# A change to a kernel

A Trainium2 kernel in raw Bass for eight cores. Each change is traced through the code before it is run; then its result is given, and at the end why.

## The inputs

The reference program's inputs, by name, type and shape, before any split over the cores:

~~~text
L0_attn_x: float32 [8, 2048, 1024]
L0_attn_ln_g: float32 [1024]
L0_attn_ln_b: float32 [1024]
L0_attn_Wx: float32 [1024, 1024]
L0_attn_Ww: float32 [1024, 1024]
L0_attn_bw: float32 [1024]
L0_attn_Wk: float32 [1024, 1024]
L0_attn_Wv: float32 [1024, 1024]
L0_attn_Wr: float32 [1024, 1024]
L0_attn_Wo: float32 [1024, 1024]
L0_ffn_ln_gamma: float32 [1024]
L0_ffn_ln_beta: float32 [1024]
L0_ffn_fc1_q: int32 [1024, 4096]
L0_ffn_fc1_scales: float32 [8, 4096]
L0_ffn_fc1_bias: float32 [4096]
L0_ffn_fc2_q: int32 [4096, 1024]
L0_ffn_fc2_scales: float32 [32, 1024]
L0_ffn_fc2_bias: float32 [1024]
~~~

## The kernel

This version passes the check below. Parts that the changes do not touch are left out, as marked.

~~~python
import itertools
import numpy as np
import ml_dtypes
from contextlib import ExitStack
import concourse.bass as bass
import concourse.mybir as mybir
from concourse.bass_utils import run_bass_kernel_spmd
F32 = mybir.dt.float32
F16 = mybir.dt.float16
BF16 = mybir.dt.bfloat16
I32 = mybir.dt.int32
AF = mybir.ActivationFunctionType
ALU = mybir.AluOpType
D = 1024
NH = 16
L = 128
W = 32
NSUB = 4
EPS = 1e-5
KSL = 8
T = 2048
NCH = T // L
K1_C = 64
R_C = 192
DEL_C = 320
EPS_C = 321
ES_C = 322
NE = 324
EST = 324
def build_constants():
    ind = np.triu(np.ones((L, L), np.float32))
    U = np.zeros((L, NE), np.float32)
    for h in range(2):
        ref = ind[:, 64 * h + 31]
        for s in range(64 * (h + 1)):
            U[:, K1_C * h + s] = ind[:, s] - ref
        for t in range(64 * h, 64 * (h + 1)):
            U[:, R_C + t] = ref - ind[:, t]
        U[:, ES_C + h] = -ref
    U[:, DEL_C] = -ind[:, 127]
    U[:, EPS_C] = ind[:, 95] - ind[:, 127]
    msk = (np.arange(L)[:, None] <= np.arange(L)[None, :]).astype(np.float32)
    return dict(c_U=U.astype(np.float16), c_MSK=msk.astype(ml_dtypes.bfloat16))
PRE = [("K", i) for i in range(8)] + [("Z", i) for i in range(2)] + [("R", i) for i in range(2)]
def slot_fill(s):
    p = s // 2 + 1
    if s == 0:
        return [[("R", 3)], [("R", 4)], [("R", 5)], [("V", 0), ("V", 1)], [("Z", 2)], [("Z", 3)],
                [], []]
    blks = [("V", 2 * s), ("V", 2 * s + 1)]
    if 0 < s and s + 1 < NCH:
        blks += [("Z", 2 * s + 2), ("Z", 2 * s + 3)]
    if s == 1:
        blks += [("R", 6), ("R", 7)]
    if 1 < s and p < NCH // 2:
        blks += [("K" if s % 2 == 0 else "R", 4 * p + j) for j in range(4)]
    return [blks[i:i + 1] for i in range(8)]
FILL = [slot_fill(s) for s in range(NCH)]
NF = 4
for _i in range(NF):
    FILL[NCH - 1][3 + _i] = [("F", _i)]
LEAD = [[("O", 2 * s - 2), ("O", 2 * s - 1)] if s else [("R", 2)] for s in range(NCH)]
ORDER = list(PRE)
for _s in range(NCH):
    ORDER += LEAD[_s]
    ORDER += [blk for pt in FILL[_s] for blk in pt]
ORDER += [("O", 2 * NCH - 2), ("O", 2 * NCH - 1)]
BLK_N = {blk: n for n, blk in enumerate(ORDER)}
NPB = 4
NW0 = 27
DQ_T = list(range(16, 62)) + list(range(16)) + [62, 63]
NST, NDQ = 46, 64
XT = [[s + 4] if s + 4 < NCH else [] for s in range(NCH)]
DQ_N = [0, 2] + [4] * 11 + [6, 4, 6]
DQ = [list(range(sum(DQ_N[:s]), sum(DQ_N[:s + 1]))) for s in range(NCH)]
def build():
    nc = bass.Bass("TRN2", target_bir_lowering=False,
                   dynamic_dma_scratch_size=2048)
    ctx = ExitStack()
    def din(name, shape, dt=F32):
        return nc.dram_tensor(name, shape, dt, kind="ExternalInput").ap()
    x = din("x", [T, D])
    cols = din("cols", [128, 128])
    bw = din("bw", [D])
    WxT, Ww = din("WxT", [D, D]), din("Ww", [D, D])
    Wk, Wv, Wr, Wo = (din(n, [D, D]) for n in ("Wk", "Wv", "Wr", "Wo"))
    q1, s1 = din("q1", [D, 4096], I32), din("s1", [8, 4096])
    q2, s2, b2f = din("q2", [4096, D], I32), din("s2", [32, D]), din("b2f", [D])
    c_U = din("c_U", [L, NE], F16)
    c_MSK = din("c_MSK", [L, 128], BF16)
    out = nc.dram_tensor("out", [T, D], F32, kind="ExternalOutput").ap()
    def dram(name, shape, dt):
        return nc.dram_tensor(name, shape, dt, kind="Internal").ap()
    u_d = dram("u_d", [T, D], F32)
    xn2_d = dram("xn2_d", [T, D], BF16)
    w1_d = dram("w1_d", [128, 32 * D], BF16)
    w2_d = dram("w2_d", [128, 32 * D], BF16)
    s1b_d = dram("s1b_d", [8, 4096], BF16)
    s2b_d = dram("s2b_d", [32, D], BF16)
    ARENA = (nc.sbuf_bytes_remaining - 64) & ~31
    arena = nc.alloc_sbuf_tensor("arena", [128, ARENA], mybir.dt.uint8)
    abase = nc.lookup_mloc(arena).addr
    at = [abase]
    def sb(name, shape, dt):
        o = at[0]
        at[0] = (o + int(np.prod(shape[1:])) * mybir.dt.size(dt) + 31) & ~31
        assert at[0] <= abase + ARENA, (name, at[0] - abase)
        return nc.alloc_sbuf_tensor_at(name, shape, dt, offset=o)
    colt = sb("colt", [128, 128], F32)
    gcol, bcol, g2col, b2col = (colt[:, KSL * i:KSL * (i + 1)] for i in range(4))
    b1col = colt[:, 32:64]
    idn = colt[:, 64:128].bitcast(BF16)
    m3c = sb("m3c", [128, 4 * NCH], F32)
    bn1, bn2, bn3 = (sb(f"bn{i}", [128, 12], F32) for i in (1, 2, 3))
    mv1 = [sb(f"mv1{i}", [128, 4], F32) for i in range(2)]
    rs1 = [sb(f"rs1{i}", [128, 2], F32) for i in range(2)]
    mv2 = [sb(f"mv2{i}", [128, 4], F32) for i in range(2)]
    mv3 = [sb(f"mv3{i}", [128, 4], F32) for i in range(2)]
    rs2 = [sb(f"rs2{i}", [128, 1], F32) for i in range(2)]
    nm3 = [sb(f"nm3{i}", [128, 1], F32) for i in range(2)]
    bnst = sb("bnst", [128, 2 * 12], F32)
    mv = sb("mv", [128, 2 * 2], F32)
    rs = sb("rs", [128, 2 * 4], F32)
    nhalf = sb("nhalf", [128, 2], F32)
    cU = sb("cU", [128, NE], F16)
    msk = sb("msk", [128, 128], BF16)
    bwrow = sb("bwrow", [128, D + 128], BF16)
    ones = bwrow[0:1, D:D + 128]
# ... lines 129 to 133 left out
    for i in range(2):
        vtm.append(sb(f"vtm{i}", [128, D], BF16))
        Eb.append(sb(f"Eb{i}", [128, KSL, EST], BF16))
    ktil = sb("ktil", [128, KSL, 64], BF16)
    kt3 = sb("kt3", [128, KSL, 128], BF16)
# ... lines 139 to 146 left out
    xn_fm[2] = sb("xn_fm2", [128, KSL, 256], BF16)
    xn_fm[0] = sb("xn_fm0", [128, KSL, 256], BF16)
    dbase = at[0]
    xb = [sb(f"xb{i}", [128, D], F32) for i in range(2)]
    zs = [sb(f"zs{i}", [128, 512], F32) for i in range(2)]
    rz = [sb(f"rz{i}", [128, 512], F32) for i in range(1)]
    xn_tm = sb("xn_tm", [128, D], BF16)
    kfm = [sb(f"kfm{i}", [128, KSL, 256], BF16) for i in range(2)]
    rfm = [sb(f"rfm{i}", [128, KSL, 256], BF16) for i in range(2)]
    spb = [sb(f"spb{i}", [128, D], F16) for i in range(2)]
    khtm = sb("khtm", [128, D], BF16)
    S = [sb(f"S{i}", [128, 512], BF16) for i in range(2)]
    Sd = sb("Sd", [128, 512], F32)
    Sa = sb("Sa", [128, 512], F32)
    yfm = [sb(f"yfm{i}", [128, D], BF16) for i in range(2)]
    dqw = [sb(f"dqw{i}", [128, D], BF16) for i in range(2)]
    wO = sb("wO", [128, KSL * D], BF16)
    dend = at[0]
    qbase = at[0]
    dqi = [sb(f"dqi{i}", [128, D], I32) for i in range(3)]
    obase = at[0]
    sc1 = sb("sc1", [128, 4 * D], BF16)
    rbase = at[0]
    xr = [sb(f"xr{i}", [128, D], F32) for i in range(3)]
    xn2b = [sb(f"xn2b{i}", [128, D], BF16) for i in range(2)]
    NRA, NRB = 6, 6
    at[0] = ebase
    wsa = [sb(f"wsa{i}", [128, D], F32) for i in range(NRA)]
    assert at[0] <= eend
    at[0] = qbase
    wsb = [sb(f"wsb{i}", [128, D], F32) for i in range(3)]
    at[0] = rbase
    wsb += [sb(f"wsb{i + 3}", [128, D], F32) for i in range(3)]
    xq = [nc.alloc_sbuf_tensor_at(f"xq{i}", [128, D], F32, offset=nc.lookup_mloc(rfm[i]).addr)
          for i in range(2)]
    at[0] = wbase
    fw1 = sb("fw1", [128, 32 * D], BF16)
    assert at[0] == hbase
    fh = sb("fh", [128, 32 * 512], BF16)
    assert at[0] <= xbase
    at[0] = xbase
    fxn2 = [sb("fxn20", [128, KSL * 512], BF16)]
    assert at[0] == dbase
    fw2 = sb("fw2", [128, 32 * D], BF16)
    fu = [sb("fu0", [128, D], F32)]
    assert at[0] <= dend
    at[0] = qbase
    fxn2.append(sb("fxn21", [128, KSL * 512], BF16))
    b2h = sb("b2h", [128, D], F32)
    assert at[0] == obase
    fo = [sb(f"fo{i}", [128, D], F32) for i in range(2)]
    assert at[0] == rbase
    ft = [sb(f"ft{i}", [128, D], F32) for i in range(2)]
    fu += [sb(f"fu{i}", [128, D], F32) for i in range(1, 3)]
    up = nc.alloc_psum_tensor("up", [128, 1024], F32).ap()
    op = nc.alloc_psum_tensor("op", [128, 512], F32).ap()
    pb = [nc.alloc_psum_tensor(f"pb{i}", [128, 512], F32).ap() for i in range(NPB)]
    tb = nc.alloc_psum_tensor("tb", [128, 512], F32).ap()
    tbb = tb.bitcast(BF16)
    mbanks = [up[:, 0:512], up[:, 512:1024], op, tb] + pb
    f1b = [up[:, 0:512], up[:, 512:1024], op]
    def sem(name):
        return ctx.enter_context(nc.semaphore(name))
    d_c0, d_const, d_bw, d_scl = sem("d_c0"), sem("d_const"), sem("d_bw"), sem("d_scl")
    d_wa = [sem(f"d_wa{i}") for i in range(NRA)]
    d_wb = [sem(f"d_wb{i}") for i in range(NRB)]
    s_init, s_bw = sem("s_init"), sem("s_bw")
    s_ck, s_cw, s_cp = sem("s_ck"), sem("s_cw"), sem("s_cp")
    s_Mmm, s_Mev = sem("s_Mmm"), sem("s_Mev")
    d_x = [sem("d_x0"), sem("d_x1")]
    d_xq = [sem("d_xq0"), sem("d_xq1")]
    s_b1, s_v1, s_p1, s_xn, s_tx, s_xnf = (sem("s_b1"), sem("s_v1"), sem("s_p1"),
                                           sem("s_xn"), sem("s_tx"), sem("s_xnf"))
    s_mm = {kd: sem(f"s_mm{kd}") for kd in "ZKRVO"}
    s_za, s_ze, s_zl, s_sp = sem("s_za"), sem("s_ze"), sem("s_zl"), sem("s_sp")
    s_re, s_rl, s_r, s_k, s_v = sem("s_re"), sem("s_rl"), sem("s_r"), sem("s_k"), sem("s_v")
    s_Emm, s_E, s_kt, s_rt, s_r0 = (sem("s_Emm"), sem("s_E"), sem("s_kt"), sem("s_rt"),
                                    sem("s_r0"))
    s_P, s_pe, s_PV, s_y = sem("s_P"), sem("s_pe"), sem("s_PV"), sem("s_y")
    s_sa, s_Sa, s_Sd, s_S = sem("s_sa"), sem("s_Sa"), sem("s_Sd"), sem("s_S")
    d_xt, d_kh = sem("d_xt"), sem("d_kh")
    d_xr = [sem(f"d_xr{i}") for i in range(3)]
    d_u = [sem(f"d_u{i}") for i in range(3)]
    d_n = [sem("d_n0"), sem("d_n1")]
    s_b2, s_v2, s_p2, s_u, s_b3, s_v3, s_p3 = (sem("s_b2"), sem("s_v2"), sem("s_p2"), sem("s_u"),
                                               sem("s_b3"), sem("s_v3"), sem("s_p3"))
    s_x2 = sem("s_x2")
    d_dqi = [sem(f"d_dqi{i}") for i in range(3)]
    d_sc = sem("d_sc")
    d_dqw = [sem("d_dqw0"), sem("d_dqw1")]
    s_dq = sem("s_dq")
    d_w1 = [sem(f"d_w1{i}") for i in range(4)]
    d_w2 = [sem(f"d_w2{i}") for i in range(6)]
    d_b2 = sem("d_b2")
    d_fx = [sem(f"d_fx{i}") for i in range(2)]
    d_mi = [sem(f"d_mi{j}") for j in range(3)]
    d_o = [sem("d_o0"), sem("d_o1")]
    s_b2h, s_fx, s_f1, s_silu, s_f2 = (sem("s_b2h"), sem("s_fx"), sem("s_f1"),
                                       sem("s_silu"), sem("s_f2"))
    s_xp, s_t, s_bn, s_mv, s_rs = sem("s_xp"), sem("s_t"), sem("s_bn"), sem("s_mv"), sem("s_rs")
    s_id, s_out = sem("s_id"), sem("s_out")
    s_free = {"Z": s_sp, "K": s_k, "R": s_re, "V": s_v, "O": s_u, "F": s_silu}
    s_mm["F"] = s_f1
    def tx_bank(c):
        return op.bitcast(BF16) if c in (1, 3) else tbb
    def x_home(c):
        if c in (2, 3):
            return xq[c - 2], 1, d_xq[c - 2]
        return xb[c % 2], (c // 2 if c >= 4 else 1), d_x[c % 2]
    def sync_prog(e):
        def x_load(c):
            dst, _, done = x_home(c)
            if c >= 4:
                e.wait_ge(s_xn, 1 + (c - 4) if c < 6 else c - 1)
            e.dma_start(out=dst[:, :], in_=x[L * c:L * (c + 1), :]).then_inc(done, 16)
        def wk_load(n):
            if n >= NRA:
                e.wait_ge(s_ck, n - NRA + 1)
            e.dma_start(out=wsa[n % NRA][:, :],
                        in_=Wk[128 * n:128 * (n + 1), :]).then_inc(d_wa[n % NRA], 16)
        def ww_load(n):
            h, j = n // 4, n % 4
            r = 8 + n
            if r - NRA < 8:
                e.wait_ge(s_ck, r - NRA + 1)
            else:
                e.wait_ge(s_cw, r - NRA - 7)
            e.dma_start(out=wsa[r % NRA][:, :].rearrange("q (a f) -> q a f", a=2),
                        in_=Ww[256 * j:256 * (j + 1), 512 * h:512 * (h + 1)].rearrange(
                            "(a q) f -> q a f", q=128)).then_inc(d_wa[r % NRA], 16)
        def wb_load(n):
            if n >= NRB:
                e.wait_ge(s_cp, n - NRB + 1)
            src = (WxT, Wr, Wv, Wo)[n // 8]
            e.dma_start(out=wsb[n % NRB][:, :],
                        in_=src[128 * (n % 8):128 * (n % 8 + 1), :]).then_inc(d_wb[n % NRB], 16)
# ... lines 283 to 349 left out
    def xr_load(e, s):
        if s >= 3:
            e.wait_ge(d_u[s % 3], 16 * (s // 3))
        e.dma_start(out=xr[s % 3][:, :],
                    in_=x[L * s:L * (s + 1), :]).then_inc(d_xr[s % 3], 16)
    def xn_transpose(e, c):
        p, t0 = c // 2, 128 * (c % 2)
        e.wait_ge(s_xn, c + 1)
        if p >= 3:
            e.wait_ge(s_mm["V"], 4 * (p - 2))
        e.dma_start_transpose(out=xn_fm[p % 3][:, :, t0:t0 + 128],
                              in_=xn_tm[:, :]).then_inc(d_xt, 16)
    def k_transpose(e, c):
        e.wait_ge(s_kt, 4 * (c + 1))
        if c:
            e.wait_ge(s_sa, c)
        e.dma_start_transpose(out=khtm[:, :].rearrange("q (k f) -> q k f", k=KSL),
                              in_=kt3[:, :, :].rearrange("q k t -> q (k t)")).then_inc(d_kh, 16)
    def attn_stores(e, c):
        e.wait_ge(s_u, 2 * (c + 1))
        e.dma_start(out=u_d[L * c:L * (c + 1), :], in_=xr[c % 3][:, :]).then_inc(d_u[c % 3], 16)
        e.wait_ge(s_x2, c + 1)
        e.dma_start(out=xn2_d[L * c:L * (c + 1), :],
                    in_=xn2b[c % 2][:, :]).then_inc(d_n[c % 2], 16)
    def dq_load(e, n):
        t = DQ_T[n]
        if t < 32:
            blk, j = t // 8, t % 8
            src = q1[128 * j:128 * (j + 1), 1024 * blk:1024 * (blk + 1)]
        else:
            src = q2[128 * (t - 32):128 * (t - 31), :]
        e.dma_start(out=dqi[n % 3][:, :], in_=src).then_inc(d_dqi[n % 3], 16)
    def dq_store(e, n):
        t = DQ_T[n]
        e.wait_ge(s_dq, n + 1)
        if n < NST:
            dst = w1_d if t < 32 else w2_d
            e.dma_start(out=dst[:, D * (t % 32):D * (t % 32 + 1)],
                        in_=dqw[n % 2][:, :]).then_inc(d_dqw[n % 2], 16)
        if n + 3 < NDQ:
            dq_load(e, n + 3)
    def fx_load(e, g):
        e.dma_start_transpose(out=fxn2[g % 2][:, :].rearrange("q (k t) -> q k t", k=KSL),
                              in_=xn2_d[512 * g:512 * (g + 1), :]).then_inc(d_fx[g % 2], 16)
    def w1_load(e, b):
        for t in range(2):
            e.wait_ge(d_dqw[t], 16 * 4 * (b - 1))
        e.dma_start(out=fw1[:, 8192 * b:8192 * (b + 1)],
                    in_=w1_d[:, 8192 * b:8192 * (b + 1)]).then_inc(d_w1[b], 16)
    def u_load(e, c):
        e.dma_start(out=fu[c % 3][:, :],
                    in_=u_d[L * c:L * (c + 1), :]).then_inc(d_mi[c % 3], 16)
    def sync_ffn(e):
        e.wait_ge(s_mm["V"], 32)
        w1_load(e, 3)
        attn_stores(e, NCH - 2)
        e.wait_ge(s_sp, 32)
        e.wait_ge(s_r, 32)
        e.wait_ge(d_xt, 16 * (NCH - 5))
# ... lines 409 to 419 left out
        for b in range(3):
            e.wait_ge(d_u[b], 16 * (6 if b == 0 else 5))
        for b in range(2):
            e.wait_ge(d_n[b], 16 * 8)
# ... lines 424 to 446 left out
    def tensor_prog(e):
# ... lines 448 to 450 left out
        e.wait_ge(s_xnf, 2)
        for k in range(KSL):
            e.wait_ge(s_ck, k + 1)
            for m in range(4):
                for q in range(2):
                    f0 = D * k + 128 * (2 * m + q)
                    ins = e.matmul(pb[m][:, 256 * q:256 * (q + 1)], wK[:, f0:f0 + 128],
                                   xn_fm[0][:, k, :], start=(k == 0 and q == 0),
                                   stop=(k == KSL - 1), skip_group_check=True)
                if k == KSL - 1:
                    ins.then_inc(s_mm["K"], 1)
            if k == 2:
                tensor_xT(e, 2)
            if k == 5:
                tensor_xT(e, 3)
        for blk in PRE[4:8]:
            tensor_block(e, blk)
        def m_mul(h, m, k):
            if k == 0:
                if h:
                    e.wait_ge(s_Mev, m + 1)
                elif m == 2:
                    e.wait_ge(s_xnf, 4)
                elif m >= 4:
                    e.wait_ge(s_k, m + 1)
            ins = e.matmul(mbanks[m], wO[:, D * k + 128 * m:D * k + 128 * (m + 1)],
                           wV[:, D * k + 512 * h:D * k + 512 * (h + 1)], start=(k == 0),
                           stop=(k == KSL - 1), skip_group_check=True)
            if k == KSL - 1:
                ins.then_inc(s_Mmm, 1)
        for h in range(2):
            kb = (6, 4)[h]
            for k in range(KSL):
                if h == 0:
                    e.wait_ge(s_cp, k + 1)
                e.wait_ge(s_cw, 4 * h + k // 2 + 1)
                if k < kb:
                    for m in range(8):
                        m_mul(h, m, k)
            for m in range(8):
                for k in range(kb, KSL):
                    m_mul(h, m, k)
        e.wait_ge(s_Mev, 16)
        for blk in PRE[8:]:
            tensor_block(e, blk)
        for s in range(NCH):
            tensor_slot(e, s)
        tensor_ffn(e)
    def tensor_xT(e, c):
        e.wait_ge(s_xn, c + 1)
        if c == 4:
            e.wait_ge(s_Mev, 16)
        if c >= 2:
            e.wait_ge(s_xnf, c - 1)
        for k in range(KSL):
            ins = e.transpose(tx_bank(c)[:, 128 * k:128 * (k + 1)], xn_tm[:, 128 * k:128 * (k + 1)],
                              idn[:, :])
        ins.then_inc(s_tx, 1)
    def tensor_block(e, blk):
        kd, idx = blk
        n = BLK_N[blk]
        bank = pb[n % NPB]
        if n >= NPB:
            pk, pi = ORDER[n - NPB]
            e.wait_ge(s_free[pk], pi + 1)
        if kd == "F":
            tensor_f1(e, 0, idx, bank)
            return
        if kd == "O":
            c, h = idx // 2, idx % 2
            e.wait_ge(s_y, 2 * c + 2)
            if idx == 0:
                e.wait_ge(s_cp, 32)
            for k in range(KSL):
                ins = e.matmul(bank, yfm[c % 2][:, 128 * k:128 * (k + 1)],
                               wO[:, D * k + 512 * h:D * k + 512 * (h + 1)], start=(k == 0),
                               stop=(k == KSL - 1), skip_group_check=True)
        elif kd in "ZV":
            c, h = idx // 2, idx % 2
            w = wM if kd == "Z" else wV
            e.wait_ge(s_xnf, c + 1)
            if kd == "Z" and idx == 0:
                e.wait_ge(s_bw, 2)
            if kd == "V" and idx == 0:
                e.wait_ge(s_cp, 24)
            xs = xn_fm[(c // 2) % 3]
            t0 = 128 * (c % 2)
            for k in range(KSL):
                ins = e.matmul(bank, xs[:, k, t0:t0 + 128],
                               w[:, D * k + 512 * h:D * k + 512 * (h + 1)], start=(k == 0),
                               stop=(k == KSL - 1 and kd == "V"), skip_group_check=True)
            if kd == "Z":
                ins = e.matmul(bank, ones, bwrow[0:1, 512 * h:512 * (h + 1)], start=False,
                               stop=True, skip_group_check=True)
        else:
            p, m = idx // 4, idx % 4
            w = wK if kd == "K" else wR
            e.wait_ge(s_xnf, 2 * p + 2)
            if kd == "R" and idx == 0:
                e.wait_ge(s_cp, 16)
            for q in range(2):
                f0 = 128 * (2 * m + q)
                for k in range(KSL):
                    ins = e.matmul(bank[:, 256 * q:256 * (q + 1)], w[:, D * k + f0:D * k + f0 + 128],
                                   xn_fm[p % 3][:, k, :], start=(k == 0), stop=(k == KSL - 1),
                                   skip_group_check=True)
        ins.then_inc(s_mm[kd], 1)
    def tensor_E(e, c, sl):
        if c == 0 and sl == 0:
            e.wait_ge(d_const, 32)
        if sl < 2:
            if c:
                e.wait_ge(s_pe, 2 * c)
        else:
            e.wait_ge(s_E, 8 * c + sl - 1)
        e.wait_ge(s_sp, 2 * c + 1 + sl // 4)
        e.matmul(up[:, 512 * (sl % 2):512 * (sl % 2) + NE], spb[c % 2][:, 128 * sl:128 * (sl + 1)],
                 cU[:, :], start=True, stop=True, skip_group_check=True).then_inc(s_Emm, 1)
    def tensor_P(e, c, hh):
        e.wait_ge(s_kt, 4 * c + 2 * (hh + 1))
        e.wait_ge(s_rt, 2 * c + hh + 1)
        if hh:
            e.wait_ge(s_pe, 2 * c + 1)
        else:
            e.wait_ge(s_E, 8 * c + 8)
        for i in range(NSUB):
            sr = W * (i + 1)
            kh = ktil if i < 2 else kt3
            for q in range(4):
                sl = 4 * hh + q
                for u in range(2):
                    ins = e.matmul(up[0:sr, 512 * u + 128 * q + 32 * i:512 * u + 128 * q + 32 * i + 32],
                                   kh[64 * u:64 * u + 64, sl, 0:sr],
                                   rtil[64 * u:64 * u + 64, sl, 32 * i:32 * i + 32],
                                   start=True, stop=True, skip_group_check=True)
        ins.then_inc(s_P, 1)
    def tensor_PV(e, c, hh):
        e.wait_ge(s_r0, 2 * c + hh + 1)
        if c or hh:
            e.wait_ge(s_y, 2 * c + hh)
        if c:
            e.wait_ge(s_S, c)
        e.wait_ge(s_v, 2 * c + 2)
        for q in range(4):
            sl = 4 * hh + q
            for u in range(2):
                e.matmul(op[64 * u:64 * u + 64, 128 * q:128 * (q + 1)],
                         S[c % 2][64 * u:64 * u + 64, 64 * sl:64 * (sl + 1)],
                         rt0[64 * u:64 * u + 64, sl, :], start=(q == 0), stop=False,
                         skip_group_check=True)
        e.wait_ge(s_pe, 2 * c + hh + 1)
        for q in range(4):
            sl = 4 * hh + q
            for u in range(2):
                h = 2 * sl + u
                ins = e.matmul(op[64 * u:64 * u + 64, 128 * q:128 * (q + 1)],
                               vtm[c % 2][:, 64 * h:64 * (h + 1)],
                               pev[hh][:, 512 * u + 128 * q:512 * u + 128 * (q + 1)],
                               start=False, stop=(q == 3), skip_group_check=True)
        ins.then_inc(s_PV, 1)
    def tensor_sadd(e, c):
        e.wait_ge(d_kh, 16 * (c + 1))
        if c:
            e.wait_ge(s_S, c)
        else:
            e.wait_ge(s_xnf, 5)
        for h in range(NH):
            ins = e.matmul(tb[64 * (h % 2):64 * (h % 2) + 64, 64 * (h // 2):64 * (h // 2) + 64],
                           khtm[:, 64 * h:64 * (h + 1)], vtm[c % 2][:, 64 * h:64 * (h + 1)],
                           start=True, stop=True, skip_group_check=True)
        ins.then_inc(s_sa, 1)
    def tensor_slot(e, s):
        def fill(i):
            for blk in FILL[s][i]:
                tensor_block(e, blk)
        tensor_E(e, s, 0)
        tensor_E(e, s, 1)
        for blk in LEAD[s]:
            tensor_block(e, blk)
        tensor_E(e, s, 2)
        tensor_E(e, s, 3)
        fill(0)
        tensor_E(e, s, 4)
        tensor_E(e, s, 5)
        fill(1)
        tensor_E(e, s, 6)
        tensor_E(e, s, 7)
        fill(2)
        if s == 0:
            tensor_xT(e, 4)
        fill(3)
        tensor_P(e, s, 0)
        fill(4)
        tensor_PV(e, s, 0)
        tensor_P(e, s, 1)
        fill(5)
        tensor_PV(e, s, 1)
        fill(6)
        if s + 1 < NCH:
            tensor_sadd(e, s)
        fill(7)
    def tensor_f1(e, g, n, bank):
        fx = fxn2[g % 2]
        if g == 0 and n % 8 == 0:
            if n < 16:
                e.wait_ge(s_dq, NST + n + 8)
            else:
                e.wait_ge(d_w1[n // 8], 16)
        for k in range(KSL):
            if n == 0:
                e.wait_ge(s_fx, KSL * g + k + 1)
            c0 = 8192 * (n // 8) + 1024 * k + 128 * (n % 8)
            ins = e.matmul(bank, fw1[:, c0:c0 + 128],
                           fx[:, 512 * k:512 * (k + 1)], start=(k == 0),
                           stop=(k == KSL - 1), skip_group_check=True)
        ins.then_inc(s_f1, 1)
    def tensor_ffn(e):
        e.wait_ge(s_pe, 2 * NCH)
        for g in range(4):
            for n in range(NF if g == 0 else 0, 32):
                N = 32 * g + n
                if N == NF + 2:
                    tensor_block(e, ("O", 2 * NCH - 2))
                    tensor_block(e, ("O", 2 * NCH - 1))
                    e.wait_ge(s_y, 2 * NCH)
# ... lines 676 to 681 left out
            for j in range(4):
                for hf in range(2):
# ... lines 684 to 686 left out
                    for k in range(32):
# ... lines 688 to 691 left out
                        if i == 0 and k >= 30:
                            e.wait_ge(s_dq, NDQ + k - 31)
                        ins = e.matmul(pb[i % 4], fh[:, 512 * k + 128 * j:512 * k + 128 * (j + 1)],
                                       fw2[:, D * k + 512 * hf:D * k + 512 * (hf + 1)],
                                       start=(k == 0), stop=(k == 31), skip_group_check=True)
                    ins.then_inc(s_f2, 1)
    def vector_prog(e):
# ... lines 699 to 701 left out
        vector_ln1(e, 0)
        vector_ln1(e, 1)
        vector_xnf(e, 0)
        vector_xnf(e, 1)
        vector_ln1(e, 2)
        vector_ln1(e, 3)
        vector_xnf(e, 2)
        vector_xnf(e, 3)
        for n in range(8):
            h, j = n // 4, n % 4
            r = 8 + n
            e.wait_ge(d_wa[r % NRA], 16 * (r // NRA + 1))
            e.tensor_copy(out=wV[:, 2 * D * j:2 * D * (j + 1)].rearrange("q (a f) -> q a f", a=2)
                          [:, :, 512 * h:512 * (h + 1)],
                          in_=wsa[r % NRA][:, :].rearrange("q (a f) -> q a f", a=2)).then_inc(s_cw, 1)
        e.wait_ge(d_bw, 32)
        for h in range(2):
            e.tensor_copy(out=bwrow[0:1, 512 * h:512 * (h + 1)],
                          in_=zs[h][0:1, :]).then_inc(s_bw, 1)
        vector_ln1(e, 4)
        for blk in PRE:
            vector_block(e, blk)
        for s in range(NCH):
            vector_slot(e, s)
        vector_ln2(e, NCH - 1)
        vector_u(e, NCH - 1)
        for n in range(NDQ - 2, NDQ):
            vector_dequant(e, n)
        vector_ffn(e)
    def vector_ln1(e, c):
        m = mv1[c % 2]
        xt, n, landed = x_home(c)
        e.wait_ge(landed, 16 * n)
        for h in range(2):
            e.bn_stats(out=bn1[:, 6 * h:6 * h + 6],
                       in_=xt[:, 512 * h:512 * (h + 1)]).then_inc(s_b1, 1)
        e.wait_ge(s_b1, 3 * c + 2)
        if c >= 2:
            e.wait_ge(s_p1, 2 * (c - 1))
        e.bn_aggr(out=m[:, 0:2], in_=bn1[:, :]).then_inc(s_b1, 1)
        e.wait_ge(s_b1, 3 * c + 3)
        e.tensor_scalar(out=m[:, 2:3], in0=m[:, 1:2], scalar1=(1.0 + EPS), scalar2=EPS * EPS,
                        op0=ALU.mult, op1=ALU.add).then_inc(s_v1, 1)
    def vector_xnf(e, c):
        p = c // 2
        t0 = 128 * (c % 2)
        if c < 5:
            e.wait_ge(s_tx, c + 1)
        else:
            e.wait_ge(d_xt, 16 * (c - 4))
        if c == 0:
            e.wait_ge(d_c0, 16)
        for k in range(KSL):
            xf = xn_fm[p % 3][:, k, t0:t0 + 128]
            ins = e.tensor_scalar(out=xf,
                                  in0=tx_bank(c)[:, 128 * k:128 * (k + 1)] if c < 5 else xf, scalar1=gcol[:, k:k + 1],
                                  scalar2=bcol[:, k:k + 1], op0=ALU.mult, op1=ALU.add)
        ins.then_inc(s_xnf, 1)
    def vector_block(e, blk):
        kd, idx = blk
        bank = pb[BLK_N[blk] % NPB]
        c, h = idx // 2, idx % 2
        if kd == "Z":
            e.wait_ge(s_zl, idx + 1)
            if c >= 2:
                e.wait_ge(s_Emm, 8 * (c - 1))
            e.scalar_tensor_tensor(out=spb[c % 2][:, 512 * h:512 * (h + 1)], in0=bank, scalar=0.0,
                                   in1=zs[idx % 2][:, :], op0=ALU.max,
                                   op1=ALU.add).then_inc(s_sp, 1)
    def vector_kt(e, c, hh):
        p, t0 = c // 2, 128 * (c % 2)
        a, b = 4 * hh, 4 * hh + 4
        Ec = Eb[c % 2]
        e.wait_ge(s_E, 8 * c + b)
        e.wait_ge(s_k, 4 * p + 2 * (hh + 1))
        e.wait_ge(s_r, 4 * p + 2 * (hh + 1))
        if c:
            e.wait_ge(s_P, 2 * c - 1 + hh)
            if hh == 0:
                e.wait_ge(d_kh, 16 * c)
                e.wait_ge(s_r0, 2 * c)
        for h, kh in enumerate((ktil, kt3)):
            n = 64 * (h + 1)
            e.tensor_mul(out=kh[:, a:b, :], in0=kfm[p % 2][:, a:b, t0:t0 + n],
                         in1=Ec[:, a:b, K1_C * h:K1_C * h + n]).then_inc(s_kt, 1)
        e.tensor_mul(out=rtil[:, a:b, :], in0=rfm[p % 2][:, a:b, t0:t0 + 128],
                     in1=Ec[:, a:b, R_C:R_C + 128]).then_inc(s_rt, 1)
    def vector_pe(e, c, hh):
        if c == 0 and hh == 0:
            e.wait_ge(d_const, 32)
        e.wait_ge(s_P, 2 * c + hh + 1)
        if c:
            e.wait_ge(s_PV, 2 * c - 1 + hh)
        e.tensor_tensor(out=pev[hh][:, :].rearrange("q (n t) -> q n t", t=128),
                        in0=up.rearrange("q (n t) -> q n t", t=128),
                        in1=msk[:, :].unsqueeze(1).broadcast_to([128, 8, 128]),
                        op=ALU.mult).then_inc(s_pe, 1)
    def vector_state(e, c):
        e.wait_ge(s_sa, c + 1)
        e.tensor_tensor(out=Sa[:, :].rearrange("q (s n) -> q s n", n=64),
                        in0=tb.rearrange("q (s n) -> q s n", n=64),
                        in1=Eb[c % 2][:, :, EPS_C:EPS_C + 1].broadcast_to([128, KSL, 64]),
                        op=ALU.mult).then_inc(s_Sa, 1)
        e.wait_ge(s_Sa, c + 1)
        e.wait_ge(s_Sd, c + 1)
        if c:
            e.wait_ge(s_PV, 2 * c)
        e.tensor_add(out=S[(c + 1) % 2][:, :], in0=Sd[:, :], in1=Sa[:, :]).then_inc(s_S, 1)
    def vector_ln2(e, c):
        m = mv2[c % 2]
        for h in range(2):
            e.wait_ge(s_mm["O"], 2 * c + h + 1)
            e.bn_stats(out=bn2[:, 6 * h:6 * h + 6],
                       in_=pb[BLK_N[("O", 2 * c + h)] % NPB]).then_inc(s_b2, 1)
        e.wait_ge(s_b2, 3 * c + 2)
        if c >= 2:
            e.wait_ge(s_p2, 2 * (c - 1))
        e.bn_aggr(out=m[:, 0:2], in_=bn2[:, :]).then_inc(s_b2, 1)
        e.wait_ge(s_b2, 3 * c + 3)
        e.tensor_scalar_add(out=m[:, 2:3], in0=m[:, 1:2], scalar1=EPS).then_inc(s_v2, 1)
    def vector_u(e, c):
        xu = xr[c % 3]
        e.wait_ge(s_p2, 2 * c + 1)
        e.wait_ge(d_xr[c % 3], 16 * (c // 3 + 1))
        for h in range(2):
            e.scalar_tensor_tensor(out=xu[:, 512 * h:512 * (h + 1)],
                                   in0=pb[BLK_N[("O", 2 * c + h)] % NPB], scalar=rs2[c % 2][:, 0:1],
                                   in1=xu[:, 512 * h:512 * (h + 1)], op0=ALU.mult,
                                   op1=ALU.add).then_inc(s_u, 1)
            e.wait_ge(s_u, 2 * c + h + 1)
            e.bn_stats(out=bn3[:, 6 * h:6 * h + 6],
                       in_=xu[:, 512 * h:512 * (h + 1)]).then_inc(s_b3, 1)
        m = mv3[c % 2]
        e.wait_ge(s_b3, 3 * c + 2)
        if c >= 2:
            e.wait_ge(s_p3, 3 * (c - 1))
        e.bn_aggr(out=m[:, 0:2], in_=bn3[:, :]).then_inc(s_b3, 1)
        e.wait_ge(s_b3, 3 * c + 3)
        e.tensor_scalar_add(out=m[:, 2:3], in0=m[:, 1:2], scalar1=EPS).then_inc(s_v3, 1)
        e.tensor_scalar(out=m[:, 3:4], in0=m[:, 1:2], scalar1=(1.0 + EPS), scalar2=EPS * EPS,
                        op0=ALU.mult, op1=ALU.add).then_inc(s_v3, 1)
    def vector_dequant(e, n):
        b, t = n % 2, DQ_T[n]
        if n == 0:
            e.wait_ge(d_sc, 32)
        e.wait_ge(d_dqi[n % 3], 16 * (n // 3 + 1))
        if n < NST:
            if n >= 2:
                e.wait_ge(d_dqw[b], 16 * (n // 2))
            dst = dqw[b][:, :]
        elif t < 32:
            if t % 8 == 0:
                e.wait_ge(s_mm["KR"[t // 8]], 32)
            dst = fw1[:, D * t:D * (t + 1)]
        else:
            if t == 62:
                e.wait_ge(s_mm["O"], 2 * NCH)
            dst = fw2[:, D * (t - 32):D * (t - 31)]
        scl = sc1[:, D * (t // 8):D * (t // 8 + 1)] if t < 32 else sc2[:, :]
        e.scalar_tensor_tensor(out=dst, in0=dqi[n % 3][:, :], scalar=-128.0, op0=ALU.add,
                               in1=scl, op1=ALU.mult).then_inc(s_dq, 1)
    def vector_slot(e, s):
        dq = iter(DQ[s])
        def fill(i):
            for blk in FILL[s][i]:
                vector_block(e, blk)
        def dequant(n=1):
            for t in itertools.islice(dq, n):
                vector_dequant(e, t)
        if 0 < s and s + 4 < NCH:
            vector_ln1(e, s + 4)
        if s:
            vector_ln2(e, s - 1)
        vector_kt(e, s, 0)
        if s:
            vector_u(e, s - 1)
        vector_kt(e, s, 1)
        if s > 1:
            dequant()
        fill(2)
        vector_pe(e, s, 0)
        for c in XT[s]:
            vector_xnf(e, c)
        if s:
            fill(3)
        fill(4)
        vector_pe(e, s, 1)
        fill(5)
        if s == NCH - 2:
            vector_fx(e, 0)
        dequant(6)
        if s + 1 < NCH:
            vector_state(e, s)
    def vector_fx(e, g):
        e.wait_ge(d_fx[g % 2], 16 * (g // 2 + 1))
        for k in range(KSL):
            sl = fxn2[g % 2][:, 512 * k:512 * (k + 1)]
            e.tensor_scalar(out=sl, in0=sl, scalar1=g2col[:, k:k + 1], scalar2=b2col[:, k:k + 1],
                            op0=ALU.mult, op1=ALU.add).then_inc(s_fx, 1)
    def vector_ffn(e):
        e.wait_ge(d_b2, 16)
        e.tensor_scalar_mul(out=b2h[:, :], in0=b2h[:, :], scalar1=0.5).then_inc(s_b2h, 1)
        for c in range(NCH):
            b, q = c % 2, c % 3
            e.wait_ge(s_xp, 2 * (c + 1))
            for hf in range(2):
                i = 2 * c + hf
                tl = ft[b][:, 512 * hf:512 * (hf + 1)]
                e.wait_ge(s_f2, i + 1)
                e.scalar_tensor_tensor(out=tl, in0=pb[i % 4], scalar=0.5, op0=ALU.mult,
                                       in1=tl, op1=ALU.add).then_inc(s_t, 1)
                e.wait_ge(s_t, i + 1)
                if c >= 2 and hf == 0:
                    e.wait_ge(s_mv, c - 1)
                e.bn_stats(out=bnst[:, 12 * b + 6 * hf:12 * b + 6 * hf + 6],
                           in_=tl).then_inc(s_bn, 1)
            e.wait_ge(s_bn, 2 * (c + 1))
            if c >= 2:
                e.wait_ge(s_rs, 4 * (c - 1))
            e.bn_aggr(out=mv[:, 2 * b:2 * b + 2],
                      in_=bnst[:, 12 * b:12 * (b + 1)]).then_inc(s_mv, 1)
            if c % 4 == 0 and c // 4 + 1 < 4:
                vector_fx(e, c // 4 + 1)
            e.wait_ge(d_mi[q], 16 * (c // 3 + 1))
            for h in range(1 if c < NCH - 1 else 2):
                fs = slice(0, D) if c < NCH - 1 else slice(512 * h, 512 * (h + 1))
                e.wait_ge(s_id, c + 1 + h)
                e.tensor_add(out=fo[b][:, fs], in0=fo[b][:, fs], in1=fu[q][:, fs]).then_inc(s_out, 1)
    def scalar_prog(e):
        e.wait_ge(s_init, 2)
        e.activation(out=nm3[0][:, :], in_=nhalf[:, 0:1], func=AF.Identity)
        for n in range(8):
            e.wait_ge(d_wa[n % NRA], 16 * (n // NRA + 1))
            e.activation(out=wK[:, D * n:D * (n + 1)], in_=wsa[n % NRA][:, :],
                         func=AF.Identity).then_inc(s_ck, 1)
        for blk in PRE[:8]:
            scalar_block(e, blk)
        for m in range(16):
            i, h = m % 8, m // 8
            e.wait_ge(s_Mmm, m + 1)
            e.activation(out=wM[:, D * i + 512 * h:D * i + 512 * (h + 1)], in_=mbanks[m % 8],
                         func=AF.Identity).then_inc(s_Mev, 1)
        for blk in PRE[8:]:
            scalar_block(e, blk)
        for s in range(NCH):
            scalar_slot(e, s)
        scalar_ffn(e)
    def scalar_block(e, blk):
        kd, idx = blk
        bank = pb[BLK_N[blk] % NPB]
        if kd == "F":
            if idx == 0:
                e.wait_ge(d_c0, 16)
                e.wait_ge(s_S, NCH - 1)
                e.wait_ge(s_PV, 2 * NCH - 2)
            e.wait_ge(s_f1, idx + 1)
            e.activation(out=fh[:, 512 * idx:512 * (idx + 1)], in_=bank, func=AF.Silu,
                         bias=b1col[:, idx:idx + 1]).then_inc(s_silu, 1)
        if kd == "Z":
            z = zs[idx % 2]
            e.wait_ge(s_mm["Z"], idx + 1)
            if idx >= 2:
                e.wait_ge(s_sp, idx - 1)
            e.activation(out=z[:, :], in_=bank, func=AF.Abs).then_inc(s_za, 1)
            e.wait_ge(s_za, idx + 1)
            e.activation(out=z[:, :], in_=z[:, :], func=AF.Exp, scale=-1.0).then_inc(s_ze, 1)
            e.wait_ge(s_ze, idx + 1)
            e.activation(out=z[:, :], in_=z[:, :], func=AF.Ln, bias=1.0).then_inc(s_zl, 1)
        elif kd == "K":
            p, m = idx // 4, idx % 4
            e.wait_ge(s_mm["K"], idx + 1)
            if p >= 2:
                e.wait_ge(s_kt, 4 * 2 * (p - 1))
            e.activation(out=kfm[p % 2][:, 2 * m:2 * m + 2, :].rearrange("q s t -> q (s t)"),
                         in_=bank, func=AF.Identity).then_inc(s_k, 1)
        elif kd == "V":
            c, h = idx // 2, idx % 2
            e.wait_ge(s_mm["V"], idx + 1)
            if c >= 2:
                e.wait_ge(s_sa, c - 1)
            e.activation(out=vtm[c % 2][:, 512 * h:512 * (h + 1)], in_=bank,
                         func=AF.Identity).then_inc(s_v, 1)
        elif kd == "R":
            p, m = idx // 4, idx % 4
            e.wait_ge(s_mm["R"], idx + 1)
            if idx:
                e.wait_ge(s_r, idx)
            e.activation(out=rz[0][:, :], in_=bank, func=AF.Exp, scale=-1.0).then_inc(s_re, 1)
            e.wait_ge(s_re, idx + 1)
            e.activation(out=rz[0][:, :], in_=rz[0][:, :], func=AF.Ln, bias=1.0).then_inc(s_rl, 1)
            e.wait_ge(s_rl, idx + 1)
            if p >= 2:
                e.wait_ge(s_rt, 2 * 2 * (p - 1))
            e.activation(out=rfm[p % 2][:, 2 * m:2 * m + 2, :].rearrange("q s t -> q (s t)"),
                         in_=rz[0][:, :], func=AF.Exp, scale=-1.0).then_inc(s_r, 1)
    def scalar_E(e, c, sl):
        e.wait_ge(s_Emm, 8 * c + sl + 1)
        if c >= 2 and sl == 0:
            e.wait_ge(s_S, c - 1)
            e.wait_ge(s_kt, 4 * (c - 1))
            e.wait_ge(s_rt, 2 * (c - 1))
            e.wait_ge(s_r0, 2 * (c - 1))
        e.activation(out=Eb[c % 2][:, sl, 0:NE],
                     in_=up[:, 512 * (sl % 2):512 * (sl % 2) + NE], func=AF.Exp).then_inc(s_E, 1)
    def scalar_y(e, c, hh):
        e.wait_ge(s_PV, 2 * c + hh + 1)
        if c >= 2:
            e.wait_ge(s_mm["O"], 2 * (c - 1))
        e.activation(out=yfm[c % 2][:, 512 * hh:512 * (hh + 1)], in_=op,
                     func=AF.Identity).then_inc(s_y, 1)
    def scalar_x2(e, c):
        e.wait_ge(s_p3, 3 * (c + 1))
        e.wait_ge(s_u, 2 * (c + 1))
        if c >= 2:
            e.wait_ge(d_n[c % 2], 16 * (c // 2))
        e.activation(out=xn2b[c % 2][:, :].rearrange("q (j k r) -> q k j r", j=8, k=8),
                     in_=xr[c % 3][:, :].rearrange("q (k j r) -> q k j r", j=8, k=8),
                     func=AF.Identity, scale=m3c[:, 4 * c + 1:4 * c + 2], bias=nm3[c % 2][:, 0:1]).then_inc(s_x2, 1)
    def scalar_slot(e, s):
        def fill(i):
            for blk in FILL[s][i]:
                scalar_block(e, blk)
        for sl in range(2):
            scalar_E(e, s, sl)
        for blk in LEAD[s]:
            scalar_block(e, blk)
        for sl in range(2, 4):
# ... lines 1029 to 1048 left out
    def scalar_ffn(e):
        for g in range(4):
            for n in range(NF if g == 0 else 0, 32):
                e.wait_ge(s_f1, 32 * g + n + 1)
                if n == 0 and g:
                    e.wait_ge(s_f2, 8 * g)
                if n == NF and g == 0:
                    e.wait_ge(s_PV, 2 * NCH)
                    e.wait_ge(s_r0, 2 * NCH)
                if n == NF + 7 and g == 0:
                    scalar_x2(e, NCH - 1)
                e.activation(out=fh[:, 512 * n:512 * (n + 1)],
                             in_=f1b[(32 * g + n - NF) % 3], func=AF.Silu,
                             bias=b1col[:, n:n + 1]).then_inc(s_silu, 1)
                if n == 4 and g:
                    scalar_out(e, 4 * g - 1)
            for j in range(3):
                scalar_out(e, 4 * g + j)
        scalar_out(e, NCH - 1)
    def scalar_out(e, c):
        b = c % 2
        e.wait_ge(s_rs, 4 * (c + 1))
        if c >= 2:
            e.wait_ge(d_o[b], 16 * (c // 2))
        for h in range(1 if c < NCH - 1 else 2):
            fs = slice(0, D) if c < NCH - 1 else slice(512 * h, 512 * (h + 1))
            e.activation(out=fo[b][:, fs], in_=ft[b][:, fs], func=AF.Identity,
                         scale=rs[:, 4 * b + 1:4 * b + 2],
                         bias=rs[:, 4 * b + 3:4 * b + 4]).then_inc(s_id, 1)
# ... lines 1078 to 1131 left out
    def gpsimd_r0(e, c, hh):
        a, b = 4 * hh, 4 * hh + 4
        e.wait_ge(s_rt, 2 * c + hh + 1)
        if c:
            e.wait_ge(s_PV, 2 * c - 1 + hh)
        e.tensor_tensor(out=rt0[:, a:b, :].rearrange("q s (i t) -> q s i t", t=64),
                        in0=rtil[:, a:b, :].rearrange("q s (i t) -> q s i t", t=64),
                        in1=Eb[c % 2][:, a:b, ES_C:ES_C + 2].unsqueeze(3).broadcast_to(
                            [128, 4, 2, 64]), op=ALU.mult).then_inc(s_r0, 1)
    def gpsimd_ln2(e, c):
        m = mv2[c % 2]
        e.wait_ge(s_v2, c + 1)
        if c >= 2:
            e.wait_ge(s_u, 2 * (c - 1))
        e.tensor_tensor(out=rs2[c % 2][:, :], in0=m[:, 2:3], in1=nhalf[:, 0:1],
                        op=ALU.pow).then_inc(s_p2, 1)
        e.wait_ge(s_p2, 2 * c + 1)
        e.tensor_scalar(out=m3c[:, 4 * c + 3:4 * c + 4], in0=m[:, 0:1], scalar1=rs2[c % 2][:, 0:1],
                        scalar2=-1.0, op0=ALU.mult, op1=ALU.mult).then_inc(s_p2, 1)
    def gpsimd_ln3(e, c):
# ... lines 1152 to 1186 left out
    def gpsimd_pre(e, c):
        b, q = c % 2, c % 3
        e.wait_ge(d_mi[q], 16 * (c // 3 + 1))
        if c >= 2:
            e.wait_ge(s_id, c - 1)
        e.tensor_scalar(out=ft[b][:, :], in0=fu[q][:, :],
                        scalar1=m3c[:, 4 * c:4 * c + 1], scalar2=m3c[:, 4 * c + 2:4 * c + 3],
                        op0=ALU.mult, op1=ALU.add).then_inc(s_xp, 1)
        e.wait_ge(s_xp, 2 * c + 1)
        e.tensor_add(out=ft[b][:, :], in0=ft[b][:, :], in1=b2h[:, :]).then_inc(s_xp, 1)
# ... lines 1197 to 1203 left out
def by_group(v):
    v = np.reshape(v, (8, 8, 16)).transpose(1, 0, 2)
    return np.ascontiguousarray(np.reshape(v, (KSL, 128)).T)
def hidden(a):
    lead = np.shape(a)[:-1]
    a = np.reshape(a, lead + (32, 32, 4))
    return np.ascontiguousarray(np.swapaxes(a, -3, -2)).reshape(lead + (4096,))
# ... lines 1211 to 1239 left out
~~~

## The check

Each version is built for the chip and then run in the instruction-level simulator with its race detector on. The run must end, and the outputs must be finite and agree with the reference within bounds. A version can fail by a data race, a semaphore race, a deadlock, NaN or inf, wrong values, a read of memory that it has not written, or a refusal by the build. The simulator fills memory that was never written with NaN and refuses most reads of bytes that still belong to an earlier tile.

## Change 1, to the kernel above

~~~diff
--- before.py
+++ after.py
@@ -65,7 +65,17 @@
     ORDER += LEAD[_s]
     ORDER += [blk for pt in FILL[_s] for blk in pt]
 ORDER += [("O", 2 * NCH - 2), ("O", 2 * NCH - 1)]
-BLK_N = {blk: n for n, blk in enumerate(ORDER)}
+BANK = {blk: n % 4 for n, blk in enumerate(PRE + LEAD[0] + [b for pt in FILL[0] for b in pt])}
+for _s in range(1, NCH):
+    BANK.update(zip(LEAD[_s], (0, 1)))
+    BANK.update(zip([b for pt in FILL[_s] for b in pt],
+                    (2, 3, 4, 2, 3, 0, 1, 2) if _s < NCH - 1 else (2, 3, 2, 3, 0, 1)))
+BANK.update({("O", 2 * NCH - 2): 2, ("O", 2 * NCH - 1): 3})
+PREV, _last = {}, {}
+for _b in ORDER:
+    if BANK[_b] < 4:
+        PREV[_b] = _last.get(BANK[_b])
+    _last[BANK[_b]] = _b
 NPB = 4
 NW0 = 27
 DQ_T = list(range(16, 62)) + list(range(16)) + [62, 63]
@@ -204,6 +214,7 @@
     tb = nc.alloc_psum_tensor("tb", [128, 512], F32).ap()
     tbb = tb.bitcast(BF16)
     mbanks = [up[:, 0:512], up[:, 512:1024], op, tb] + pb
+    pb.append(tb)
     f1b = [up[:, 0:512], up[:, 512:1024], op]
     def sem(name):
         return ctx.enter_context(nc.semaphore(name))
@@ -508,10 +519,11 @@
         ins.then_inc(s_tx, 1)
     def tensor_block(e, blk):
         kd, idx = blk
-        n = BLK_N[blk]
-        bank = pb[n % NPB]
-        if n >= NPB:
-            pk, pi = ORDER[n - NPB]
+        bank = pb[BANK[blk]]
+        if blk not in PREV:
+            e.wait_ge(s_Sa, idx // 2)
+        elif PREV[blk]:
+            pk, pi = PREV[blk]
             e.wait_ge(s_free[pk], pi + 1)
         if kd == "F":
             tensor_f1(e, 0, idx, bank)
@@ -612,6 +624,7 @@
         e.wait_ge(d_kh, 16 * (c + 1))
         if c:
             e.wait_ge(s_S, c)
+            e.wait_ge(s_sp, 2 * c + 3)
         else:
             e.wait_ge(s_xnf, 5)
         for h in range(NH):
@@ -759,7 +772,7 @@
         ins.then_inc(s_xnf, 1)
     def vector_block(e, blk):
         kd, idx = blk
-        bank = pb[BLK_N[blk] % NPB]
+        bank = pb[BANK[blk]]
         c, h = idx // 2, idx % 2
         if kd == "Z":
             e.wait_ge(s_zl, idx + 1)
@@ -812,7 +825,7 @@
         for h in range(2):
             e.wait_ge(s_mm["O"], 2 * c + h + 1)
             e.bn_stats(out=bn2[:, 6 * h:6 * h + 6],
-                       in_=pb[BLK_N[("O", 2 * c + h)] % NPB]).then_inc(s_b2, 1)
+                       in_=pb[BANK[("O", 2 * c + h)]]).then_inc(s_b2, 1)
         e.wait_ge(s_b2, 3 * c + 2)
         if c >= 2:
             e.wait_ge(s_p2, 2 * (c - 1))
@@ -825,7 +838,7 @@
         e.wait_ge(d_xr[c % 3], 16 * (c // 3 + 1))
         for h in range(2):
             e.scalar_tensor_tensor(out=xu[:, 512 * h:512 * (h + 1)],
-                                   in0=pb[BLK_N[("O", 2 * c + h)] % NPB], scalar=rs2[c % 2][:, 0:1],
+                                   in0=pb[BANK[("O", 2 * c + h)]], scalar=rs2[c % 2][:, 0:1],
                                    in1=xu[:, 512 * h:512 * (h + 1)], op0=ALU.mult,
                                    op1=ALU.add).then_inc(s_u, 1)
             e.wait_ge(s_u, 2 * c + h + 1)
@@ -948,7 +961,7 @@
         scalar_ffn(e)
     def scalar_block(e, blk):
         kd, idx = blk
-        bank = pb[BLK_N[blk] % NPB]
+        bank = pb[BANK[blk]]
         if kd == "F":
             if idx == 0:
                 e.wait_ge(d_c0, 16)
~~~

### Trace

1. The diff, in order.
 - `BLK_N` goes. `BANK` (0 to 4) names each block's bank, and `PREV` names the previous occupant for banks 0 to 3 only.
 - `pb.append(tb)` makes `pb[4]` the bank `tb`.
 - `tensor_block` picks its bank from `BANK`. It waits on `s_Sa` for blocks absent from `PREV`, else on the `s_free` semaphore of `PREV[blk]`.
 - `tensor_sadd` gains `e.wait_ge(s_sp, 2 * c + 3)` for c > 0.
 - `vector_block`, `vector_ln2`, `vector_u` and `scalar_block` index with `BANK`.

2. `BANK` by hand. The PRE blocks (12), R2, and the slot 0 fill R3, R4, R5, V0, V1, Z2, Z3 take n % 4. So R2 is in bank 0, R3 in 1, R4 in 2, R5 in 3, V0 in 0, V1 in 1, Z2 in 2, Z3 in 3, as before.
 Slot 1 has O0 and O1 in 0 and 1. Its fill is V2, V3, Z4, Z5, R6, R7 in 2, 3, 4, 2, 3, 0.
 A middle slot, s = 6, has p = 4 and fill V12, V13, Z14, Z15, K16 to K19 in 2, 3, 4, 2, 3, 0, 1, 2.
 Slot 14 has p = 8, so no K or R: V28, V29, Z30, Z31 in 2, 3, 4, 2.
 Slot 15 has V30, V31, F0 to F3 in 2, 3, 2, 3, 0, 1. O30 and O31 take 2 and 3. Every block of `ORDER` has an entry.

3. Does appending to `pb` disturb other lists? `mbanks = [...] + pb` is evaluated before the append and makes a new list, so it keeps eight entries. The FFN's printed uses are `pb[i % 4]`, and the K start uses `pb[m]` for m in 0..3. Nothing printed indexes past them. Whether a left-out line still uses `BLK_N` cannot be seen.

4. Are occupants of banks 0 to 3 released properly? The first four blocks K0 to K3 have `PREV` equal to None, and `elif PREV[blk]` skips them.
 V2 in bank 2 waits for Z2, `s_sp >= 3`. V3 in bank 3 waits for Z3, `s_sp >= 4`. O0 in bank 0 follows V0, `s_v >= 1`; O1 follows V1, `s_v >= 2`.
 In slot 6, Z15 (bank 2) follows V12 by `s_v >= 13`, K16 (bank 3) follows V13 by `s_v >= 14`, K17 (bank 0) follows O10 by `s_u >= 11`, and K19 (bank 2) follows Z15 by `s_sp >= 16`.
 The `s_u` increment of an O block comes from `vector_u`, whose read is the last one of that bank; `vector_ln2`'s `bn_stats` came before, and `vector_u` waits for `s_p2`, which descends from it. The end is alike: O30 follows F0 by `s_silu >= 1`. These releases are sound.

5. Now bank 4, the even Z blocks. `if BANK[_b] < 4:` keeps them out of `PREV`, so `e.wait_ge(s_Sa, idx // 2)` applies. Which values arise? The bank-4 blocks are Z(2s+2) for s = 1 to 14, and idx // 2 = s + 1. So Z4 waits for `s_Sa >= 2`, Z14 for `s_Sa >= 7`, Z30 for `s_Sa >= 15`.

6. Who raises `s_Sa`? The only printed increment is in `vector_state`, one per call: `op=ALU.mult).then_inc(s_Sa, 1)`. It is followed by `e.wait_ge(s_Sa, c + 1)`, which fits one increment per chunk. After `vector_state(e, 0)` the value is 1, and after `vector_state(e, s)` it is s + 1. gpsimd's left-out lines could touch this semaphore in principle; nothing printed suggests it, and a second increment would defeat that `c + 1` wait.

7. Is the value s + 1 available when Z(2s+2) is reached? Take slot 1. `fill(2)` in `tensor_slot(e, 1)` issues Z4, after E slices 6 and 7. TensorE has run `tensor_sadd(e, 0)` at the end of slot 0, so `s_sa` reaches 1 and `vector_state(e, 0)` brings `s_Sa` to 1.
 Z4 needs 2, which comes from `vector_state(e, 1)`. That begins with `e.wait_ge(s_sa, c + 1)`, here `s_sa >= 2`. The second increment of `s_sa` is at the end of `tensor_sadd(e, 1)`, issued between `fill(6)` and `fill(7)` of the same tensor slot 1, behind Z4 on the same queue. TensorE cannot get there: its sequence stands at the wait for Z4.

8. Could the off-by-one be only apparent, with Z4 traced in a later slot? `slot_fill(1)` gives `("Z", 2 * s + 2)` = Z4, and `blks[i:i + 1]` puts index 2 at point 2. So Z4 belongs to slot 1. The new line in `tensor_sadd`, `s_sp >= 2 * c + 3`, gives 5 for c = 1, which is Z4's evacuation, confirming that Z4 is meant to precede `tensor_sadd(e, 1)`. The two waits contradict each other: Z4 after state 1, state 1 after sadd 1, sadd 1 after Z4. The bank is already free for Z4 once state 0 has read `tb`, at `s_Sa` = 1.

9. Do other engines have a way out? `vector_block` for Z4 waits on `s_zl >= 5`, which needs ScalarE's Z4 chain, and that begins with `s_mm["Z"] >= 5`, which TensorE never raises. VectorE stops at `fill(2)` of slot 1, before its own `vector_state(e, 1)`. So VectorE is held as well, by the same block.

10. Can something fail before that point? Slot 0 keeps the old banks and equivalent waits. `tb` in slot 0 carries xT(4), then sadd(0), whose `e.wait_ge(s_xnf, 5)` is unchanged. No Z block uses `tb` before slot 1. In slot 1, O0, O1, V2 and V3 are ordered by step 4. No access up to Z4 is unordered by the printed lines, and no PSUM operand becomes illegal: Z4 in `tb` is an ordinary fp32 bank of 512 columns.

11. Forecast. The bank assignment and the ordinary releases hold, but the wait for bank 4 asks for one increment too many on every schedule, starting with Z4 in slot 1. TensorE, then ScalarE and VectorE, should stand for ever: a deadlock, met before any output could be compared.

Verdict before the run: it deadlocks (chance of passing: 2 in 100).

### Result

The version deadlocked.

~~~text
DeadlockException: Deadlock detected!
simulate(): machine quiescent with 5 timeline(s) still parked — deadlock:
  Core 0: PE waits for DVE, DVE waits for ACT, ACT waits for PE.
  Core 0: PE is stuck at I-1454 (EventSemaphore, just before kernel.py:551): s_Sa (Sem157) is 1 and must be >= 2. DVE I-8111 (TensorTensor, kernel.py:814) would add 1, but comes 27 instructions after I-8084, where DVE is stuck; 13 more instructions would add to it.
  Core 0: DVE is stuck at I-8084 (EventSemaphore, just before kernel.py:781): s_zl (Sem140) is 4 and must be >= 5. ACT I-9741 (Activation, kernel.py:982) would add 1, but comes 6 instructions after I-9735, where ACT is stuck; 27 more instructions would add to it.
  Core 0: ACT is stuck at I-9735 (EventSemaphore, just before kernel.py:978): s_mmZ (Sem133) is 4 and must be >= 5. PE I-1464 (Matmult, kernel.py:555) would add 1, but comes 10 instructions after I-1454, where PE is stuck; 27 more instructions would add to it.
  Core 0: PL is stuck at I-11169 (EventSemaphore, just before kernel.py:1133): s_v1 (Sem128) is 6 and must be >= 7. DVE I-8123 (TensorScalarPtr, kernel.py:756) would add 1, but comes 39 instructions after I-8084, where DVE is stuck; 9 more instructions would add to it.
  Core 0: SP is stuck at I-264 (EventSemaphore, just before kernel.py:398): s_dq (Sem184) is 0 and must be >= 1. DVE I-8107 (TensorScalarPtr, kernel.py:874) would add 1, but comes 23 instructions after I-8084, where DVE is stuck; 63 more instructions would add to it.
~~~

## Trying a fix

Steps 5 to 8 found it: `s_Sa` is 1 and must be >= 2 is Z4's `e.wait_ge(s_Sa, idx // 2)`, whose count comes from `vector_state(e, 1)`, behind Z4's own evacuation. Z(2s+2) needs only state s-1, so the count must be `idx // 2 - 1`; no other printed wait has the slip.

~~~diff
--- before.py
+++ after.py
@@ -522,5 +522,5 @@
         bank = pb[BANK[blk]]
         if blk not in PREV:
-            e.wait_ge(s_Sa, idx // 2)
+            e.wait_ge(s_Sa, idx // 2 - 1)
         elif PREV[blk]:
             pk, pi = PREV[blk]
~~~

Z4 now waits for 1 and Z30 for 14, each raised at the end of the preceding VectorE slot, after its read of `tb`. In the other direction `s_sp >= 2 * c + 3` holds the next `tensor_sadd` behind the Z evacuation: 5 for Z4, 31 for Z30. Banks 0 to 3 keep exact releases, and the last O blocks stay in 2 and 3. The remaining risk is an ordering in left-out lines that leaned on the old rotation. Chance of passing: 91 in 100.

The patched version passed the check.

The run confirms that `idx // 2 - 1` ends the deadlock and that the left-out lines tolerate the new bank order; the patched version was not run on a chip. The patch cures the fault: each bank-4 block still follows the read of `tb` by the preceding state update. Nothing of the change is given up. The added `s_sp` wait was not tested alone, and the printed code shows no other place to mend.

## Why change 1 failed

The deciding rule comes from the code: a queue that waits for a count which needs a later instruction of that same queue never moves. Before the change no Z block used `tb`: blocks rotated over four banks with `s_free` waits, and `tensor_sadd` was ordered behind the last read of `tb` by its wait on `s_S`, or for chunk 0 by its wait on `s_xnf`. A chip would hang too; the Trainium skill's page on debugging hangs lists unsatisfiable semaphore waits among the usual kernel-level causes.

The trace in hindsight. Steps 5 to 8 decided it and hold, and step 9's account of ScalarE and VectorE matches the ring in the message. Step 6 left open whether unseen gpsimd lines raise `s_Sa`; the message names a DVE instruction as the one that would add to it, and the value of 1 agrees. Step 3 left open a leftover use of `BLK_N`; the build reached simulation, which settles it for this version. Step 4's releases after slot 1 were not reached in the failing version; the patched version passed with them.

To carry over. When a PSUM bank is shared between a block and a once-per-slot group of matmuls, compute the wait's value for the first such block and check that the increment needed does not depend, even through other engines, on work queued behind it on the same engine.
